# A change to a kernel

A Trainium2 kernel in raw Bass. Each change is traced through the code before it is run; then its result is given, and at the end why.

## The inputs

The reference program's inputs, by name, type and shape:

~~~text
x: float32 [128, 64, 128]
adj: float32 [64, 64]
L0_gnn_W1: float32 [128, 128]
L0_gnn_b1: float32 [128]
L0_gnn_W2: float32 [128, 128]
L0_gnn_b2: float32 [128]
L0_ffn_router_w: float32 [8, 128]
L0_ffn_w1: float32 [8, 341, 128]
L0_ffn_w2: float32 [8, 128, 341]
L0_ffn_w3: float32 [8, 341, 128]
L1_gnn_W1: float32 [256, 128]
L1_gnn_b1: float32 [256]
L1_gnn_g1: float32 [256]
L1_gnn_be1: float32 [256]
L1_gnn_W2: float32 [128, 256]
L1_gnn_b2: float32 [128]
L1_gnn_g2: float32 [128]
L1_gnn_be2: float32 [128]
L1_ffn_Wr: float32 [128, 8]
L1_ffn_W1s: float32 [128, 512]
L1_ffn_b1s: float32 [512]
L1_ffn_W2s: float32 [512, 128]
L1_ffn_b2s: float32 [128]
L1_ffn_W1p: float32 [8, 128, 512]
L1_ffn_b1p: float32 [8, 512]
L1_ffn_W2p: float32 [8, 512, 128]
L1_ffn_b2p: float32 [8, 128]
~~~

## The kernel

This version passes the check below. Parts that the changes do not touch are left out, as marked.

~~~python
import numpy as np
import concourse.bass as bass
from concourse import mybir
from contextlib import ExitStack
F32 = mybir.dt.float32
I32 = mybir.dt.int32
U32 = mybir.dt.uint32
ALU = mybir.AluOpType
ACT = mybir.ActivationFunctionType
AX = mybir.AxisListType
N = 64
P = 128
D = 128
STEPS = N - 2
HALF = N // 2
POINTS = (16, 28, 28)
MOST = max(POINTS)
PASSES = len(POINTS)
REFINE = 3
BIG = 1e15
ND, NP, NA = 12, 6, 5
LEVELS = 6
EARLY_SUMS = 108
SCALE_AT = 9
LATE_SUMS = 2 * N + 1 - EARLY_SUMS
C_ID = 0
C_ONE = C_ID + P
C_LOW = C_ONE + P
C_FLIP = C_LOW + N
C_PAIR = C_FLIP + N
C_GRID = C_PAIR + P
C_PT = C_GRID + POINTS[0]
C_DOWN = C_PT + MOST
C_J = C_DOWN + N
C_THR = C_J + 1
C_COLS = C_THR + N
def constants():
    c = np.zeros((P, C_COLS), np.float32)
    i = np.arange(P)
    c[:, C_ID:C_ID + P] = np.eye(P)
# ... lines 41 to 51 left out
    def __init__(self, eng, sem):
        self.eng, self.sem, self.n = eng, sem, 0
    def inc(self, ins):
        self.n += 1
        ins.then_inc(self.sem, 1)
        return self.n
    def chain(self, ins):
        self.eng.wait_ge(self.sem, self.inc(ins))
        return self.n
class Events:
    MADE = dict(
# ... lines 63 to 71 left out
    def __init__(self, S):
        self.sem = {name: S(f"eig_{engine}_event") for engine, names in self.MADE.items() for name in names}
        self.place = {name: i + 1 for names in self.MADE.values() for i, name in enumerate(names)}
    def on(self, name):
        return self.sem[name], 1
    def at(self, name):
        return self.sem[name], self.place[name]
def eig_memory(sb, wide):
    m = {}
    for name, shape in dict(
        A=[N, N], AT=[P, N], rowsum=[P, 4], dinv=[P, 4], dd=[P, N], L=[N, N], H=[N, N],
        Ah=[P, N], QT=[N, N], Q=[N, N], c=[N, 8], AI=[N, 2 * N],
        T=[N, N], QA=[N, N], B=[N, N], VR=[N, N], VRT=[N, N], hjunk=[N, N], SS=[N, N], VV=[N, N], YY=[N, N], F=[N, N],
        PA=[N, N], PAT=[N, N], PB=[N, N], PBT=[N, N], WA=[N, N], WB=[N, N], YTN=[N, N],
        TB=[P, N], EB=[P, N], NE2=[P, N], lim=[P, 8], xs=[P, MOST], RC=[P, MOST], cnt=[P, MOST], below=[N, P],
        JX=[P, MOST], SG=[P, 4 * MOST],
        TX1=[P, N], PV1=[P, N],
        PVC=[P, N], DM=[N, N], g=[N, N], g2=[N, N], onehot=[N, N], rf=[N, N], rb=[N, N], zf=[N, N], zb=[N, N],
        Z=[N, N], ZT=[N, N], sq=[N, N], zc=[N, 8],
        X=[N, N], XT=[N, N], R=[N, N], AX=[N, N], LD=[N, N], den=[N, N], num=[N, N], E0=[N, N], mask=[N, N], GR=[N, N], sq2=[N, N], den2=[N, N], inv=[N, N], NEB=[N, N], picks=[N, 2], chosen=[P, MOST],
        W=[N, N], sg=[N, 12], sc=[N, 24], UT2=[N, P],
    ).items():
        m[name] = sb("eg_" + name, shape)
    size = HALF * MOST
    m["picks"] = m["picks"].bitcast(U32)
# ... lines 97 to 102 left out
def at_step(k):
    trailing = N - 1 - k
    return trailing, trailing - 1
def tridiagonal_vector(nc, dve, S, E, C, m, ps):
    V, c, SS = nc.vector, m["c"], m["SS"]
    hd, hp, ha = S("hh_dve"), S("hh_pe"), S("hh_act")
    A = m["AI"][:, N:2 * N]
# ... lines 110 to 115 left out
        def done(n):
            dve.wait_ge(hd, k * ND + n)
# ... lines 118 to 150 left out
def tridiagonal_tensor(nc, pe, S, E, C, m, ps):
    T = nc.tensor
    hd, hp = S("hh_dve"), S("hh_pe")
    A = m["AI"][:, N:2 * N]
# ... lines 155 to 157 left out
        def from_column(out, rows, col, rhs):
            T.matmul(out, A[0:rows, col:col + 1].to_broadcast([rows, N]), rhs, start=True, stop=True).then_inc(hp, 1)
# ... lines 160 to 169 left out
def tridiagonal_scalar(nc, act, S, E, C, m, ps, t):
    F = nc.scalar
# ... lines 172 to 194 left out
def basis_tensor(nc, pe, S, E, C, m, ps):
    T = nc.tensor
# ... lines 197 to 233 left out
CHAIN = 2 + 4 * (HALF - 1)
def sect_at(p):
    return sum(CHAIN + (10 if n == 0 else 8 if n + 1 < PASSES else 6) for n in range(p))
def sections_vector(nc, dve, S, E, C, m, ps, t, rest):
    V = nc.vector
    TB, NE2, lim = m["TB"], m["NE2"], m["lim"]
    sect = S("sect_dve")
    for p, points in enumerate(POINTS):
        done = [sect_at(p)]
        TX, PV = m["TX"][p], m["PV"][p]
        xs, RC, JX, cnt = (m[n][:, 0:points] for n in ("xs", "RC", "JX", "cnt"))
        def link(ins):
            done[0] += 1
            ins.then_inc(sect, 1)
            dve.wait_ge(sect, done[0])
        places = C[:, C_PT:C_PT + points] if p else C[:, C_GRID:C_GRID + points]
        link(V.tensor_scalar(xs, places, lim[:, 4:5], lim[:, 3:4], ALU.mult, ALU.add))
        if p:
            dve.wait_ge(S("sect_sign"), p * HALF)
        link(V.tensor_tensor(TX, TB[:, 0:HALF].unsqueeze(2).to_broadcast([P, HALF, points]),
                             xs.unsqueeze(1).to_broadcast([P, HALF, points]), ALU.subtract))
        last = TX[:, 0, :]
        halves = (slice(0, points // 2), slice(points // 2, points))
        def step(ins):
            done[0] += 1
            ins.then_inc(sect, 1)
        for i in range(1, HALF):
# ... lines 261 to 269 left out
            if p == 1 and i == SCALE_AT:
                first_norm_scale(nc, dve, rest, S, E, t)
        dve.wait_ge(sect, done[0])
        link(V.reciprocal(RC[0:N, :], last[0:N, :]))
# ... lines 274 to 295 left out
def sections_scalar(nc, act, S, E, m, t):
    SG = m["SG"].rearrange("p (w q) -> p w q", w=4)
# ... lines 298 to 315 left out
def sections_tensor(nc, pe, S, E, C, m, ps):
    T = nc.tensor
    pair = C[:, C_PAIR:C_PAIR + P]
    SG = m["SG"].rearrange("p (w q) -> p w q", w=4)
# ... lines 320 to 334 left out
def eig_vector(nc, dve, S, E, C, m, ps, t, rest):
    UB, UTB, AHB = t["UB"], t["UTB"], t["AHB"]
    V = nc.vector
# ... lines 338 to 340 left out
    A, AT = m["A"], m["AT"]
# ... lines 342 to 386 left out
    SS, AI, F = m["SS"], m["AI"], m["F"]
# ... lines 388 to 417 left out
    ch(V.tensor_scalar(lim[:, 4:5], lim[:, 2:3], 2.0 / (N * POINTS[0] + 1), None, ALU.mult))
    sections_vector(nc, dve, S, E, C, m, ps, t, rest)
    TX, PV, RC = m["TX1"], m["PV1"], m["RC"]
    points = POINTS[-1]
# ... lines 422 to 425 left out
    a = own.inc(V.copy_predicated(m["PICK"], m["chosen"].unsqueeze(1).to_broadcast([P, HALF - 1, points]),
                                  m["PV"][-1][:, 1:HALF, :]))
    V.scalar_tensor_tensor(out=m["JX"][:, 0:points], in0=m["xs"][:, 0:points], scalar=1.0, in1=RC[:, 0:points], op0=ALU.mult,
                           op1=ALU.mult, accum_out=lim[:, 6:7]).then_inc(*E.on("lam_ready"))
    dve.wait_ge(own.sem, a)
# ... lines 431 to 440 left out
    DF, DM, NEB = m["PVC"][0:N, :], m["DM"], m["NEB"]
# ... lines 442 to 467 left out
    Z = m["Z"]
# ... lines 469 to 478 left out
    cuts, after = slice(15, 48, 16), slice(16, 49, 16)
# ... lines 480 to 569 left out
def eig_tensor(nc, pe, S, E, C, m, ps):
    T = nc.tensor
    ident, ones, flip = C[0:N, C_ID:C_ID + N], C[0:N, C_ONE:C_ONE + P], C[0:N, C_FLIP:C_FLIP + N]
    twice = C[0:N, C_PAIR:C_PAIR + P]
    def mm(out, lhsT, rhs):
        return T.matmul(out, lhsT, rhs, start=True, stop=True)
# ... lines 576 to 616 left out
    pe.wait_ge(*E.at(f"x_ready{REFINE}"))
    mm(ps[0][0:N, 0:N], m["X"][:, :], m["Q"][:, :]).then_inc(*E.on("w_ready"))
    pe.wait_ge(*E.at("ut_ready"))
    mm(ps[1][:, 0:N], m["UT2"][:, :], ident).then_inc(*E.on("blocks_ready"))
    mm(ps[2][:, 0:N], twice, m["UT2"][:, 0:N]).then_inc(*E.on("turned_blocks_ready"))
def eig_pool(nc, pool, S, m):
    pool.wait_ge(S("sect_dve"), sect_at(1))
    nc.gpsimd.memset(m["PICK"], 0.0).then_inc(S("sect_blank"), 1)
def eig_scalar(nc, act, S, E, C, m, ps, t):
    act.wait_ge(S("const_in"), 16)
    act.wait_ge(*E.at("deg_ready"))
    act.wait_ge(S("eig_dve"), 1)
    nc.scalar.activation(m["c"][:, 2:4], m["c"][:, 0:2], ACT.Sqrt).then_inc(*E.on("deg_root"))
    tridiagonal_scalar(nc, act, S, E, C, m, ps, t)
    basis_scalar(nc, act, S, E, m, ps)
    sections_scalar(nc, act, S, E, m, t)
    act.wait_ge(*E.at("znorm2"))
    nc.scalar.activation(m["zc"][:, 3:4], m["zc"][:, 2:3], ACT.Sqrt).then_inc(*E.on("znorm"))
    act.wait_ge(*E.at("turned_blocks_ready"))
    nc.scalar.copy(t["UTB"][0:N, 0:N], ps[2][0:N, 0:N]).then_inc(S("ut_half"), 1)
    nc.scalar.copy(t["UTB"][N:P, N:P], ps[2][N:P, 0:N]).then_inc(*E.on("ut_blocks"))
TILES = 16
PAIRS = 4
TOK = PAIRS * P
E8 = 8
HID0 = 341
CH0 = [(0, 128), (128, 128), (256, 85)]
CH1 = 4
EPS = 1e-5
GQ = 8
GROUPS = N // GQ
GT = GQ // PAIRS
TS = 256
TOKENS = TILES * TOK
NT = (2 * TOKENS + E8 * (TS - 1)) // TS
CAP = TOKENS + TS
ROW = P + 2
NOWHERE = 1 << 20
WB = (2 * HID0 + 3 * P, 2 * CH1 * P + CH1)
WST = (WB[0], WB[1] + P)
WSH = 2 * CH1 * P + CH1 + P
CHUNKS = (3, CH1)
BLOCKS = 10
SPLIT = (True, True)
PURE = -(-(TOKENS - E8 * (TS - 1)) // TS)
FIRSTS = (TOKENS + E8 * (TS - 1)) // TS
EARLY = 54
RING = 18
EACH = 8
ZERO = E8 * CAP * ROW // (P * BLOCKS)
K_TRI = 0
K_W8 = K_TRI + P
K_RESET = K_W8 + E8 * GQ
K_CARRY = K_RESET + 2 * E8 * GQ
K_BASE = K_CARRY + E8
K_IOTA = K_BASE + E8
K_J = K_IOTA + 32
K_J256 = K_J + 1
K_R2 = K_J256 + 1
K_OFF = K_R2 + 2
K_COLS = K_OFF + E8
def route_constants():
    c = np.zeros((P, K_COLS), np.float32)
    i = np.arange(P)
    c[:, K_TRI:K_TRI + P] = i[:, None] < i[None, :]
    c[:, K_W8:K_W8 + E8 * GQ] = np.repeat(E8 - np.arange(E8), GQ)
    c[:, K_RESET:K_RESET + 2 * E8 * GQ] = np.tile(np.arange(GQ) > 0, 2 * E8)
    c[0, K_CARRY:K_CARRY + E8] = CAP * np.arange(E8)
    c[:, K_BASE:K_BASE + E8] = CAP * np.arange(E8)
    c[:, K_IOTA:K_IOTA + 32] = TS * np.arange(32)
    c[:, K_J] = i
    c[:, K_J256] = TS * i
    c[:, K_R2] = 2 * i
    c[:, K_R2 + 1] = 2 * i + 1
    c[:, K_OFF:K_OFF + E8] = np.arange(E8)
    return c
SM = {}
def small_layout():
    at = 0
    for name, n in dict(w1g0=P, w2g0=P, b1g0=1, wr0=E8, wr1=E8, w1g1=2 * P, b1g1=2, w2g1=2 * P, b2g1=1, g1=2, be1=2,
                        g2=1, be2=1, b2row=TOK).items():
        SM[name] = (at, at + n)
        at += n
    return at
SMALL = small_layout()
def group(ap):
    return ap.rearrange("p (e q) -> p q e", e=E8)
def by_expert(ap):
    return ap.rearrange("p (e q) -> p e q", q=GQ)
def per_q(ap):
    return ap.unsqueeze(2).to_broadcast([P, GQ, E8])
ROUTED = dict(lg=TILES, lg_free=GROUPS, carried=GROUPS, rank=GROUPS, slots=2 * GROUPS, shift=GROUPS, gap=GROUPS, exp=2 * GROUPS,
              picked=GROUPS, gates=GROUPS, total=1, limits=1, limit_row=1, first=1)
SENT = [16 * N if split else 32 * N for split in SPLIT]
def due(s, lag):
    g, rest = divmod(s - lag, GT)
    return [g] if rest == 0 and 0 <= g < GROUPS else []
class Router:
    def __init__(self, nc, S, K, t, ps, layer):
        self.nc, self.S, self.K, self.t, self.layer = nc, S, K, t, layer
        self.split = SPLIT[layer]
        self.ways = 2 if self.split else 1
        self.lg, self.rank = ps[5][:, 0:E8 * GQ], ps[7][:, 0:self.ways * E8 * GQ]
        self.total, self.limit = ps[5][:, 256:256 + self.ways * E8], ps[5][:, 272:272 + NT]
    def s(self, name):
        return self.S(f"route_{name}")
    def past(self, name, n):
        return ROUTED[name] * self.layer + n
    def logits(self, pe, tile, xT):
        g = tile // GT
        if tile % GT == 0 and g >= 1:
            pe.wait_ge(self.s("lg_free"), self.past("lg_free", g))
        for q in range(PAIRS):
            at = (tile % GT) * PAIRS + q
            ins = self.nc.tensor.matmul(group(self.lg)[:, at, :], xT[:, q * P:(q + 1) * P],
                                        self.t[f"wr{self.layer}"], start=True, stop=True)
        ins.then_inc(self.s("lg"), 1)
# ... lines 734 to 767 left out
    def marks(self):
        r = self.t["rt"]
        return r["o"] if self.split else r["s"]
    def exp(self, act, g):
        s, c = self.s, self.t["rc"]
        if self.layer == 0:
            act.wait_ge(s("shift"), self.past("shift", g + 1))
            self.nc.scalar.activation(self.t["rt"]["x"], self.t["rt"]["x"], ACT.Exp).then_inc(s("exp"), 1)
        act.wait_ge(s("gap"), self.past("gap", g + 1))
        self.nc.scalar.activation(c["e2"], c["d"], ACT.Exp).then_inc(s("exp"), 1)
    def count(self, pe, g):
        T, r = self.nc.tensor, self.t["rt"]
        ones = self.t["ones"]
        pe.wait_ge(self.s("picked"), self.past("picked", g + 1))
        if g >= 1:
            pe.wait_ge(self.s("slots"), self.past("slots", 2 * g))
        T.matmul(self.rank, self.K[:, K_TRI:K_TRI + P], self.marks(), start=True, stop=False)
        T.matmul(self.rank, ones, r["e"][:, 0:self.ways * E8 * GQ], start=False, stop=True).then_inc(self.s("rank"), 1)
# ... lines 786 to 798 left out
    def gates(self, dve, own, g):
# ... lines 800 to 809 left out
        own.chain(V.reciprocal(c["m1"], c["mx"]))
        V.tensor_copy(self.t["pay"][:, qs, P + 1], c["m1"]).then_inc(own.sem, 1); own.n += 1
        own.chain(V.tensor_tensor(self.t["gate2"][:, qs], c["m1"], c["e2"], ALU.mult))
        V.nop().then_inc(s("gates"), 1)
    def scatter(self, pool, g, xs, ready):
        pool.wait_ge(self.s("slots"), self.past("slots", 2 * (g + 1)))
        pool.wait_ge(self.s("gates"), self.past("gates", g + 1))
        ready(g)
        for q in range(g * GQ, (g + 1) * GQ):
            self.send(q, 0, xs).then_inc(self.s("sent"), 16)
    def mark_second(self, pool):
        self.all_sent(pool)
        self.nc.gpsimd.iota(self.t["payi"][:, :, P], pattern=[[1, N]], base=TOKENS, channel_multiplier=N
                            ).then_inc(self.s("marked"), 1)
        self.nc.gpsimd.tensor_copy(self.t["pay"][:, :, P + 1], self.t["gate2"]).then_inc(self.s("marked"), 1)
        pool.wait_ge(self.s("marked"), 2 * (self.layer + 1))
    def send(self, q, k, xs):
        return self.nc.gpsimd.indirect_dma_start(
            out=xs, out_offset=bass.IndirectOffsetOnAxis(ap=self.t["slot"][:, k, q:q + 1], axis=0),
            in_=self.t["pay"][:, q, :], in_offset=None, bounds_check=E8 * CAP - 1, oob_is_err=False)
    def all_sent(self, eng):
        eng.wait_ge(self.s("sent"), sum(SENT[:self.layer + 1]))
    def table(self, dve, own):
        V, K, c, S, s = self.nc.vector, self.K, self.t["rc"], self.S, self.s
# ... lines 834 to 838 left out
        def by_part(ap):
            return ap.rearrange("p (k e) -> p k e", e=E8)
        def each_part(ap):
            return ap.unsqueeze(1).to_broadcast([P, parts, E8])
# ... lines 843 to 883 left out
    def real_rows(self, dve, own):
        V, K, s = self.nc.vector, self.K, self.s
        dve.wait_ge(s("limit_row"), self.past("limit_row", 1))
        for h in range(2):
            own.chain(V.tensor_scalar(self.t["real"][:, :, h], self.limit, K[:, K_R2 + h:K_R2 + h + 1],
                                      None, ALU.is_gt))
    def second_slots(self, own, ahead, base, step, look):
        V, second = self.nc.vector, self.t["second"]
        look = look.rearrange("p (q e) -> p q e", e=E8)
        own.inc(V.tensor_copy(step[:, 0:1], ahead[:, 0:1]))
        own.inc(V.tensor_tensor(step[:, 1:E8], ahead[:, 1:E8], ahead[:, 0:E8 - 1], ALU.subtract))
        own.chain(V.tensor_tensor(look, second.unsqueeze(2).to_broadcast([P, N, E8]),
                                  base.unsqueeze(1).to_broadcast([P, N, E8]), ALU.is_ge))
        own.chain(V.tensor_tensor(look, look, step.unsqueeze(1).to_broadcast([P, N, E8]), ALU.mult))
        own.chain(V.tensor_reduce(self.t["after"], look, AX.X, ALU.add))
        V.tensor_tensor(self.t["slot"][:, 1, :], second, self.t["after"], ALU.add).then_inc(self.s("second"), 1)
    def sum_counts(self, pe):
        s = self.s
        pe.wait_ge(s("carried"), self.past("carried", GROUPS))
        self.nc.tensor.matmul(self.total, self.t["ones"], self.t["carry"][:, GROUPS, :], start=True,
                              stop=True).then_inc(s("total"), 1)
    def spread_limits(self, pe):
        s = self.s
        pe.wait_ge(s("limits"), self.past("limits", 1))
        self.nc.tensor.matmul(self.limit, self.t["ones"], self.t["tb"]["diag"][:, 0:NT], start=True,
                              stop=True).then_inc(s("limit_row"), 1)
def pairs(ap):
    return ap.rearrange("p (q d) -> p q d", q=PAIRS)
def norm_sums(V, dve, own, t, x, eps_sem):
    for q in range(PAIRS):
        n = own.inc(V.bn_stats(t["bn"][:, q, :], x[:, q, :]))
    dve.wait_ge(own.sem, n)
    for q in range(PAIRS):
        n = own.inc(V.bn_aggr(t["mv"][:, q, :], t["bn"][:, q, :]))
    dve.wait_ge(own.sem, n)
    V.tensor_scalar(t["sd"][:, 0, :], t["mv"][:, :, 1], EPS, None, ALU.add).then_inc(eps_sem, 1)
# ... lines 920 to 938 left out
def first_norm_root(nc, act, S, E, t):
    A, l = nc.scalar, t["l1"]
    act.wait_ge(S("l1_sq"), N)
    A.activation(l["var"], l["sq"], ACT.Copy, scale=1.0 / D, bias=EPS).then_inc(*E.on("l1_var"))
    act.wait_ge(*E.at("l1_var"))
    A.activation(l["root"], l["var"], ACT.Sqrt).then_inc(*E.on("l1_root"))
def first_norm_scale(nc, dve, own, S, E, t):
    V, l = nc.vector, t["l1"]
    dve.wait_ge(*E.at("l1_root"))
    own.chain(V.reciprocal(l["inv"], l["root"]))
    V.tensor_tensor(l["off"], l["nm"], l["inv"], ALU.mult).then_inc(*E.on("l1_scale"))
def first_norm_apply(nc, act, S, E, t, q):
    l = t["l1"]
    if q == 0:
        act.wait_ge(*E.at("l1_scale"))
    nc.scalar.activation(t["mixed"][:, q, 0:P], t["X"][:, q, :], ACT.Identity, bias=l["off"][:, q:q + 1],
                         scale=l["inv"][:, q:q + 1]).then_inc(S("l1_done"), 1)
A0_STEPS = TILES + 5
def gnn0_pe(nc, pe, S, E, t, ps, route):
    T = nc.tensor
    for s in range(A0_STEPS):
        if s < TILES:
# ... lines 961 to 968 left out
            for q in range(PAIRS):
                ins = T.matmul(ps[0][:, q * P:(q + 1) * P], t["mixed"][:, s * PAIRS + q, 0:P], t["UB"], start=True, stop=True)
            ins.then_inc(S("a0_agg"), 1)
        for g in due(s, GT + 4):
            route.count(pe, g)
# ... lines 974 to 981 left out
        if 3 <= s < TILES + 3:
# ... lines 983 to 985 left out
            for q in range(PAIRS):
                ins = T.transpose(ps[4][:, q * P:(q + 1) * P], t["pay"][:, (s - 3) * PAIRS + q, 0:P], t["ident"])
            ins.then_inc(S("a0_t"), 1)
        if s < TILES:
# ... lines 990 to 1001 left out
def gnn0_act(nc, act, S, t, ps, route):
    A = nc.scalar
    act.wait_ge(S("small_in"), 16)
    for s in range(A0_STEPS):
# ... lines 1006 to 1008 left out
        if s < TILES:
            act.wait_ge(S("a0_agg"), s + 1)
            if s >= 2:
                act.wait_ge(S("a0_h"), s - 1)
# ... lines 1013 to 1023 left out
        if s < TILES:
            act.wait_ge(S("a0_h"), s + 1)
            if s >= 2:
                act.wait_ge(S("a0_o"), s - 1)
            A.activation(t["gh"][s % 2], ps[1][:, :], ACT.Relu, bias=t["b1g0"]).then_inc(S("a0_gh"), 1)
        for g in due(s, GT + 3):
            route.exp(act, g)
def gnn0_dve(nc, dve, own, S, t, ps, route):
    V, X = nc.vector, t["X"]
    dve.wait_ge(S("a0_rows"), 1)
    V.tensor_copy(t["rows"], ps[6][:, 0:1]).then_inc(S("a0_rows_out"), 1)
    dve.wait_ge(S("cleared"), 16 * BLOCKS)
    for s in range(A0_STEPS):
        if 2 <= s < TILES + 2:
            T = s - 2
            dve.wait_ge(S("a0_root"), T + 1)
            own.chain(V.reciprocal(t["sd"][:, 2, :], t["sd"][:, 1, :]))
            for q in range(PAIRS):
                ins = V.tensor_scalar(t["pay"][:, T * PAIRS + q, 0:P], X[:, T * PAIRS + q, :], t["mv"][:, q, 0:1],
                                      t["sd"][:, 2, q:q + 1], ALU.subtract, ALU.mult)
            ins.then_inc(S("a0_xh2"), 1)
        for g in due(s, GT + 3):
            route.choose(dve, own, g)
        for g in due(s, GT + 4):
            route.place(dve, own, g)
            route.gates(dve, own, g)
        if 1 <= s <= TILES:
            T = s - 1
            xt = X[:, T * PAIRS:(T + 1) * PAIRS, :]
            dve.wait_ge(S("a0_out"), s)
            dve.wait_ge(S("a0_pre"), s)
            if T >= 1:
                dve.wait_ge(S("a0_xh2"), T)
            V.tensor_tensor(xt, xt, pairs(ps[3][:, :]), ALU.add).then_inc(S("a0_xadd"), 1)
            dve.wait_ge(S("a0_xadd"), T + 1)
            norm_sums(V, dve, own, t, xt, S("a0_var"))
def clear_rows(nc, pool, S, zeros, xs):
    nc.gpsimd.memset(zeros, 0.0).then_inc(S("zeros"), 1)
    pool.wait_ge(S("zeros"), 1)
    pool.wait_ge(S("x_in"), 32)
    blocks = xs.rearrange("r c -> (r c)").rearrange("(n p x) -> n p x", p=P, x=ZERO)
    for n in range(BLOCKS):
        pool.dma_start(blocks[n], zeros).then_inc(S("cleared"), 16)
    pool.wait_ge(S("cleared"), 16 * BLOCKS)
def mark_first(nc, pool, S, t, layer):
    nc.gpsimd.iota(t["payi"][:, :, P], pattern=[[1, N]], base=0, channel_multiplier=N).then_inc(S("ids"), 1)
    pool.wait_ge(S("ids"), layer + 1)
def gnn0_pool(nc, pool, S, t, route, xs):
    mark_first(nc, pool, S, t, 0)
    pool.wait_ge(S("a0_rows_out"), 1)
    pool.wait_ge(S("small_in"), 16)
    nc.gpsimd.tensor_scalar(t["b2mixed"], t["b2row"], t["rows"], None, ALU.mult).then_inc(S("a0_b2"), 1)
    pool.wait_ge(S("a0_b2"), 1)
    pool.wait_ge(S("l1_done"), N)
    for T in range(TILES):
        xt = t["X"][:, T * PAIRS:(T + 1) * PAIRS, :]
        nc.gpsimd.tensor_tensor(xt, xt, pairs(t["b2mixed"]), ALU.add).then_inc(S("a0_pre"), 1)
    def ready(g):
        pool.wait_ge(S("a0_xh2"), GT * (g + 1))
    for g in range(GROUPS):
        route.scatter(pool, g, xs, ready)
def uses(slot, ways):
    return len(range(slot, NT, ways))
FIRST_LAYER = dict(w=NT, t=NT, xt=NT, goal=NT, ys=NT, freed=NT - 3, up=3 * NT, hs=3 * NT, hh=3 * NT,
                   down=3 * NT)
FIRST_LAYER.update({f"xin{i}": 16 * uses(i, 4) for i in range(4)})
FIRST_LAYER.update({f"back{i}": 32 * uses(i, 3) for i in range(3)})
def experts_sp(nc, sp, S, t, route, xs, planes):
    layer = route.layer
    s = lambda n: S(f"tile_{n}")
    past = lambda name, n: FIRST_LAYER[name] * layer + n
    route.all_sent(sp)
    sp.wait_ge(S("route_first"), layer + 1)
    for j in range(NT):
        if route.split and j == PURE:
            sp.wait_ge(S("route_sent_second"), 16 * N * sum(SPLIT[:layer + 1]))
        at = sp.value_load(t["first"][j:j + 1, 0:1], min_val=0, max_val=E8 * CAP - TS)
        if j >= 4:
            sp.wait_ge(s("t"), past("t", j - 3))
            sp.wait_ge(s("goal"), past("goal", j - 3))
            sp.wait_ge(s("ys"), past("ys", j - 3))
        sp.dma_start(t["xin"][j % 4], xs[bass.ds(at, TS), :].rearrange("(p h) c -> p (h c)", h=2)
                     ).then_inc(s(f"xin{j % 4}"), 16)
        if EARLY <= j < EARLY + TILES:
            fetch_early(sp, S, t, planes, layer, j - EARLY)
def experts_pool(nc, pool, S, t, route, xs, planes):
    layer = route.layer
    s = lambda n: S(f"tile_{n}")
    past = lambda name, n: FIRST_LAYER[name] * layer + n
    def give_back(j):
        pool.wait_ge(s("goal"), past("goal", j + 1))
        if j >= 3:
            pool.wait_ge(s(f"back{j % 3}"), past(f"back{j % 3}", 32 * (j // 3)))
            pool.nop().then_inc(s("freed"), 1)
        pool.wait_ge(s("ys"), past("ys", j + 1))
        for h in range(2):
            nc.gpsimd.indirect_dma_start(
                out=planes, out_offset=bass.IndirectOffsetOnAxis(ap=t["goal"][:, j * 2 + h:j * 2 + h + 1], axis=0),
                in_=t["ysb"][j % RING][:, h, :], in_offset=None, bounds_check=2 * TOKENS - 1, oob_is_err=False,
            ).then_inc(s(f"back{j % 3}"), 16)
    j = 0
    if route.split:
        pool.wait_ge(S("route_second"), sum(SPLIT[:layer + 1]))
        route.mark_second(pool)
        for q in range(N):
            route.send(q, 1, xs).then_inc(S("route_sent_second"), 16)
            if q % EACH == EACH - 1:
                give_back(j)
                j += 1
    for j in range(j, NT):
        give_back(j)
def experts_dve(nc, dve, own, S, t, ps, route):
# ... lines 1136 to 1138 left out
    V, W = nc.vector, t["W"]
    def weights(j):
        expert = dve.value_load(t["expert"][j:j + 1, 0:1], min_val=0, max_val=E8 - 1)
        if j >= 2:
            dve.wait_ge(s("down"), past("down", CHUNKS[layer] * (j - 1)))
        if layer == 1:
            if j >= 2:
                dve.wait_ge(s("biased"), j - 1)
            V.tensor_copy(t["wst"][j % 2][:, WB[1]:WST[1]], t["b2p"][:, bass.ds(expert * P, P)]).then_inc(s("b2"), 1)
        V.tensor_copy(t["wst"][j % 2][:, 0:WB[layer]], W[:, bass.ds(expert * WB[layer], WB[layer])]).then_inc(s("w"), 1)
    def turned(j):
        dve.wait_ge(s(f"xin{j % 4}"), past(f"xin{j % 4}", 16 * (j // 4 + 1)))
        V.copy_predicated(t["goal"][:, 2 * j:2 * j + 2], t["real"][:, j, :],
                          t["xini"][j % 4].rearrange("p (h c) -> p h c", h=2)[:, :, P]).then_inc(s("goal"), 1)
        dve.wait_ge(s("t"), past("t", j + 1))
        if j >= 2:
            dve.wait_ge(s("down"), past("down", CHUNKS[layer] * (j - 1)))
        V.tensor_copy(t["xte"][j % 2], ps[6][:, 0:TS]).then_inc(s("xt"), 1)
# ... lines 1157 to 1198 left out
def experts_act(nc, act, S, t, ps, layer):
    s = lambda n: S(f"tile_{n}")
    past = lambda name, n: FIRST_LAYER[name] * layer + n
    A = nc.scalar
    n_c = CHUNKS[layer]
    for j in range(NT):
        for c in range(n_c):
            n = n_c * j + c
            act.wait_ge(s("up"), past("up", n + 1))
            if layer == 0:
                w = CH0[c][1]
                if j >= 1:
                    act.wait_ge(s("hh"), past("hh", n - 2))
                A.activation(t["hs"][c][0:w, :], ps[c][0:w, 0:TS], ACT.Silu).then_inc(s("hs"), 1)
            else:
                if j >= 1:
                    act.wait_ge(s("down"), past("down", n - 3))
                A.activation(t["hh"][c], ps[c][:, 0:TS], ACT.Gelu,
                             bias=t["wst"][j % 2][:, 2 * CH1 * P + c:2 * CH1 * P + c + 1]).then_inc(s("hh"), 1)
def experts_pe(nc, pe, S, t, ps, layer):
    s = lambda n: S(f"tile_{n}")
    past = lambda name, n: FIRST_LAYER[name] * layer + n
    T = nc.tensor
    n_c = CHUNKS[layer]
    def turn_in(j):
        pe.wait_ge(s(f"xin{j % 4}"), past(f"xin{j % 4}", 16 * (j // 4 + 1)))
        if j >= 1:
            pe.wait_ge(s("xt"), past("xt", j))
        for h in range(2):
            ins = T.transpose(ps[6][:, h * P:(h + 1) * P], t["xin"][j % 4][:, h * ROW:h * ROW + P], t["ident"])
        ins.then_inc(s("t"), 1)
    def up(j, c):
# ... lines 1231 to 1242 left out
    def down(j, c):
        n = CH0[c][1] if layer == 0 else P
        at = 2 * HID0 if layer == 0 else CH1 * P
        pe.wait_ge(s("hh"), past("hh", n_c * j + c + 1))
        if c == 0 and j >= 2:
            pe.wait_ge(s("ys"), past("ys", j - 1))
        for h in range(2):
            ins = T.matmul(ps[4 + j % 2][:, h * P:(h + 1) * P], t["hh"][c][0:n, h * P:(h + 1) * P],
                           t["wst"][j % 2][0:n, at + c * P:at + (c + 1) * P], start=(c == 0 and h == 0),
                           stop=(c == n_c - 1 and h == 1))
        ins.then_inc(s("down"), 1)
# ... lines 1254 to 1264 left out
def plane(planes, k, T):
    return planes.rearrange("(k p q) c -> k p q c", k=2, p=P)[k][:, T * PAIRS:(T + 1) * PAIRS, :]
def fetch_early(sp, S, t, planes, layer, T):
    if T == 0:
        sp.wait_ge(S("tile_freed"), FIRST_LAYER["freed"] * layer + FIRSTS)
    if T >= 4:
        sp.wait_ge(S("early_add"), TILES * layer + T - 3)
    sp.dma_start(t["yb"][T], plane(planes, 0, T)).then_inc(S(f"early{T % 4}"), 16)
def fetch_second(sp, S, t, planes, layer):
    sp.wait_ge(S("early_add"), TILES * (layer + 1))
    for w in range(3):
        sp.wait_ge(S(f"tile_back{w}"), 32 * uses(w, 3) * (layer + 1))
    for T in range(TILES):
        if T >= 8:
            sp.wait_ge(S("late_add"), TILES * layer + T - 7)
        sp.dma_start(t["yb"][T], plane(planes, 1, T)).then_inc(S(f"late{T % 8}"), 16)
def add_plane(V, dve, S, t, layer, T, name, lanes):
    xt = t["X"][:, T * PAIRS:(T + 1) * PAIRS, :]
    dve.wait_ge(S(f"{name}{T % lanes}"), 16 * (TILES // lanes * layer + T // lanes + 1))
    V.tensor_tensor(xt, xt, t["yb"][T], ALU.add).then_inc(S(f"{name}_add"), 1)
MIX_STEPS = TILES + 4
def mix_dve(nc, dve, own, S, t):
    V = nc.vector
    for s in range(MIX_STEPS):
# ... lines 1289 to 1291 left out
        if s >= 4:
            T = s - 4
# ... lines 1294 to 1305 left out
def mix_act(nc, act, S, t, ps):
    A = nc.scalar
    for s in range(MIX_STEPS):
# ... lines 1309 to 1311 left out
        if 2 <= s <= TILES + 1:
            T = s - 2
# ... lines 1314 to 1317 left out
        if 1 <= s <= TILES:
            T = s - 1
# ... lines 1320 to 1327 left out
        if 3 <= s <= TILES + 2:
            T = s - 3
# ... lines 1330 to 1333 left out
def mix_pe(nc, pe, S, t, ps):
    T = nc.tensor
# ... lines 1336 to 1351 left out
def batch_norm_dve(nc, dve, own, S, t, n, chunks, stats, gamma, beta, out):
    V = nc.vector
    dve.wait_ge(S(f"bn{n}_stats"), chunks * TILES)
    for c in range(chunks):
        own.chain(V.bn_aggr(t["bmv"][:, c, :], stats[:, c, :]))
    V.tensor_scalar(t["bsd"][:, 0:chunks], t["bmv"][:, 0:chunks, 1], EPS, None, ALU.add).then_inc(S(f"bn{n}_var"), 1)
    dve.wait_ge(S(f"bn{n}_root"), 1)
    own.chain(V.reciprocal(t["bsd"][:, 4:4 + chunks], t["bsd"][:, 2:2 + chunks]))
    own.chain(V.tensor_tensor(out[:, 0, :], t["bsd"][:, 4:4 + chunks], gamma, ALU.mult))
    own.chain(V.tensor_tensor(t["bsd"][:, 6:6 + chunks], t["bmv"][:, 0:chunks, 0], out[:, 0, :], ALU.mult))
    V.tensor_tensor(out[:, 1, :], beta, t["bsd"][:, 6:6 + chunks], ALU.subtract).then_inc(S(f"bn{n}_ready"), 1)
def batch_norm_act(nc, act, S, t, n, chunks):
    act.wait_ge(S(f"bn{n}_var"), 1)
    nc.scalar.activation(t["bsd"][:, 2:2 + chunks], t["bsd"][:, 0:chunks], ACT.Sqrt).then_inc(S(f"bn{n}_root"), 1)
def out_act(nc, act, S, t):
    act.wait_ge(S("bn1_ready"), 1)
    for T in range(TILES):
        if T >= 3:
            act.wait_ge(S("o_mm"), T - 2)
        for c in range(2):
            ins = nc.scalar.activation(t["hid"][T % 3][:, c, :], t["HP"][:, c, T * TOK:(T + 1) * TOK], ACT.Relu,
                                       bias=t["bn1"][:, 1, c:c + 1], scale=t["bn1"][:, 0, c:c + 1])
        ins.then_inc(S("o_hid"), 1)
def out_pe(nc, pe, S, t, ps):
    for T in range(TILES):
        pe.wait_ge(S("o_hid"), T + 1)
        if T >= 3:
            pe.wait_ge(S("o_out"), T - 2)
        for c in range(2):
            ins = nc.tensor.matmul(ps[T % 3][:, :], t["w2g1"][:, c * P:(c + 1) * P], t["hid"][T % 3][:, c, :],
                                   start=(c == 0), stop=(c == 1))
        ins.then_inc(S("o_mm"), 1)
def out_dve(nc, dve, S, t, ps):
    V = nc.vector
    for T in range(TILES):
        tk = slice(T * TOK, (T + 1) * TOK)
        dve.wait_ge(S("o_mm"), T + 1)
        V.tensor_scalar(t["OUT1"][:, tk], ps[T % 3][:, :], t["b2g1"], None, ALU.add).then_inc(S("o_out"), 1)
        dve.wait_ge(S("o_out"), T + 1)
        V.bn_stats(t["bno"][:, 0, T * 6:(T + 1) * 6], t["OUT1"][:, tk]).then_inc(S("bn2_stats"), 1)
A1_STEPS = TILES + 7
LAG = 6
RATE = 6
UNITS = 2 * CH1 * TILES
A1_STEPS = 3 + -(-UNITS // RATE)
PLACED = TILES + 3
def units(s):
    return range(max(0, RATE * (s - 3)), min(UNITS, max(0, RATE * (s - 2))))
def unit(n):
    i, k = divmod(n, 2 * CH1)
    return i, k, k in (0, 1, 3, 5), (0, 1, 0, 2, 1, 3, 2, 3)[k]
def gnn1_pe(nc, pe, S, t, ps, route):
    T = nc.tensor
    def up(i, c):
        n = CH1 * i + c
        if c == 0:
            pe.wait_ge(S("a1_xT"), i + 1)
        if n >= 2:
            pe.wait_ge(S("a1_hh"), n - 1)
        T.matmul(ps[2 + c % 2][:, :], t["WS"][:, c * P:(c + 1) * P], t["x1"][i], start=True,
                 stop=True).then_inc(S("a1_up"), 1)
    def down(i, c):
        pe.wait_ge(S("a1_hh"), CH1 * i + c + 1)
        if c == 0 and i >= 2:
            pe.wait_ge(S("a1_xsh"), i - 1)
        for q in range(PAIRS):
            ins = T.matmul(ps[4 + 2 * (i % 2)][:, q * P:(q + 1) * P], t["sh"][c][:, q * P:(q + 1) * P],
                           t["WS"][:, (CH1 + c) * P:(CH1 + c + 1) * P], start=(c == 0 and q == 0),
                           stop=(c == CH1 - 1 and q == PAIRS - 1))
        ins.then_inc(S("a1_down"), 1)
    def shared(n):
        i, k, rising, c = unit(n)
        if rising:
            up(i, c)
        else:
            down(i, c)
    pe.wait_ge(S("w1_in"), 32)
    for s in range(A1_STEPS):
# ... lines 1430 to 1445 left out
        if 2 <= s < TILES + 2:
# ... lines 1447 to 1450 left out
            for q in range(PAIRS):
                ins = T.transpose(ps[1][:, q * P:(q + 1) * P], t["pay"][:, i * PAIRS + q, 0:P], t["ident"])
            ins.then_inc(S("a1_t2"), 1)
        for n in todo[2:4]:
# ... lines 1455 to 1460 left out
def gnn1_act(nc, act, S, t, ps, route):
    A = nc.scalar
    def gelu(n):
        i, k, rising, c = unit(n)
        if not rising:
            return
        n = CH1 * i + c
        act.wait_ge(S("a1_up"), n + 1)
        if n >= CH1:
            act.wait_ge(S("a1_down"), n - CH1 + 1)
        A.activation(t["sh"][c], ps[2 + c % 2][:, :], ACT.Gelu,
                     bias=t["WS"][:, 2 * CH1 * P + c:2 * CH1 * P + c + 1]).then_inc(S("a1_hh"), 1)
# ... lines 1473 to 1489 left out
def gnn1_dve(nc, dve, own, S, t, ps, route):
    V, X = nc.vector, t["X"]
    def affine(T):
        if T >= 2:
            dve.wait_ge(S("a1_t1"), T - 1)
        V.tensor_scalar(t["mgm"][T % 2], t["OUT1"][:, T * TOK:(T + 1) * TOK], t["bn2"][:, 0, 0:1], t["bn2"][:, 1, 0:1],
                        ALU.mult, ALU.add).then_inc(S("a1_gm"), 1)
    def add_shared(i):
        xt = X[:, i * PAIRS:(i + 1) * PAIRS, :]
        dve.wait_ge(S("a1_xh"), i + 1)
        dve.wait_ge(S("a1_down"), CH1 * (i + 1))
        V.tensor_tensor(xt, xt, pairs(ps[4 + 2 * (i % 2)][:, :]), ALU.add).then_inc(S("a1_xsh"), 1)
    dve.wait_ge(S("bn2_ready"), 1)
    affine(0)
    for s in range(A1_STEPS):
        if s + 1 < TILES:
            affine(s + 1)
        if 1 <= s <= TILES:
            T = s - 1
            dve.wait_ge(S("a1_root"), s)
            own.chain(V.reciprocal(t["sd"][:, 2, :], t["sd"][:, 1, :]))
            for q in range(PAIRS):
                ins = V.tensor_scalar(t["pay"][:, T * PAIRS + q, 0:P], X[:, T * PAIRS + q, :], t["mv"][:, q, 0:1],
                                      t["sd"][:, 2, q:q + 1], ALU.subtract, ALU.mult)
            ins.then_inc(S("a1_xh"), 1)
# ... lines 1515 to 1542 left out
    for n in units(A1_STEPS - 1):
        i, k, rising, c = unit(n)
        if k == 2 * CH1 - 1:
            add_shared(i)
def gnn1_pool(nc, pool, S, t, route, xs):
    pool.wait_ge(S("bn2_ready"), 1)
    mark_first(nc, pool, S, t, 1)
    def ready(g):
        pool.wait_ge(S("a1_xh"), GT * (g + 1))
    for g in range(GROUPS):
        route.scatter(pool, g, xs, ready)
def last_dve(nc, dve, S, t):
    V = nc.vector
    for T in range(TILES):
        dve.wait_ge(S("early_add"), TILES + T + 1)
        add_plane(V, dve, S, t, 1, T, "late", 8)
def last_store(pool, S, t, out):
    for T in range(TILES):
        qs = slice(T * PAIRS, (T + 1) * PAIRS)
        pool.wait_ge(S("late_add"), TILES + T + 1)
        pool.dma_start(out[:, qs, :], t["X"][:, qs, :]).then_inc(S("stored"), 16)
    pool.wait_ge(S("stored"), 16 * TILES)
def build(nc, d, out, scratch):
    with ExitStack() as ctx:
        def sb(name, shape):
            return ctx.enter_context(nc.sbuf_tensor(name, shape, F32))
        sems = {}
        def S(name):
            if name not in sems:
                sems[name] = ctx.enter_context(nc.semaphore(name))
            return sems[name]
        xs, planes = scratch
        ps = [ctx.enter_context(nc.psum_tensor(f"bank{i}", [P, 512], F32)) for i in range(8)]
        C = sb("consts", [P, C_COLS])
        K = sb("kroute", [P, K_COLS])
        small = sb("small", [P, SMALL])
        X = sb("X", [P, N, D])
        U1 = sb("u1", [P, TOKENS])
        PAY = sb("pay", [P, 2 * N * ROW])
        W = sb("wreg", [P, E8 * WB[1] + WSH])
        assert E8 * WB[0] <= E8 * WB[1] + WSH
        work = sb("work", [P, 10 * TOK])
        t = dict(X=X, W=W, ident=C[:, C_ID:C_ID + P], ones=C[:, C_ONE:C_ONE + P])
        for name, (a, b) in SM.items():
            t[name] = small[:, a:b]
        for name in ("UB", "UTB", "AHB"):
            t[name] = sb(name, [P, P])[:, :]
        t["pay"], t["mixed"] = [PAY[:, k * N * ROW:(k + 1) * N * ROW].rearrange("p (q r) -> p q r", r=ROW) for k in range(2)]
        t["payi"] = PAY[:, :].bitcast(I32)[:, 0:N * ROW].rearrange("p (q r) -> p q r", r=ROW)
        t["HP"] = PAY[:, 0:2 * TOKENS].rearrange("p (c t) -> p c t", c=2)
        t["OUT1"] = U1[:, :]
        t["yb"] = [pairs(U1[:, T * TOK:(T + 1) * TOK]) for T in range(TILES)]
        t["WS"] = W[:, E8 * WB[1]:E8 * WB[1] + WSH]
        r = sb("rt", [P, 11 * E8 * GQ])
        t["rt"] = {n: r[:, k * E8 * GQ:(k + 1) * E8 * GQ] for k, n in enumerate(("a", "b", "x", "s", "lg", "o1", "o2"))}
        t["rt"].update({n: r[:, k * E8 * GQ:(k + 2) * E8 * GQ] for n, k in (("o", 5), ("i", 7), ("e", 9))})
        r = sb("rc", [P, 6 * GQ])
        t["rc"] = {n: r[:, k * GQ:(k + 1) * GQ] for k, n in enumerate(("m1", "m2", "mx", "d", "e2", "z"))}
        ways = [2 if split else 1 for split in SPLIT]
        carry = sb("carry", [P, sum(ways) * (GROUPS + 1) * E8])
        slot = ctx.enter_context(nc.sbuf_tensor("slot", [P, 2, 2, N], I32))
        ints = ctx.enter_context(nc.sbuf_tensor("ints", [P, 2, 2], I32))
        goal = ctx.enter_context(nc.sbuf_tensor("goal", [P, 2, 2 * NT], I32))
        real = ctx.enter_context(nc.sbuf_tensor("real", [P, 2, 2 * NT], U32))
        r = sb("tb", [P, 8 * 3 * E8 + P + 1])
        t["tb"] = {n: r[:, k * 3 * E8:(k + 1) * 3 * E8] for k, n in enumerate(("n", "k", "end", "start", "u", "m", "e", "f"))}
        t["tb"]["diag"] = r[:, 24 * E8:24 * E8 + P]
        t["tb"]["v"] = r[:, 24 * E8 + P:24 * E8 + P + 1]
        t["bn"], t["mv"], t["sd"] = sb("bn", [P, PAIRS, 6]), sb("mv", [P, PAIRS, 2]), sb("sd", [P, 3, PAIRS])
        nm = sb("norm", [P, 2, 2, PAIRS])
        t["norm"] = [nm[:, w, :, :] for w in range(2)]
        t["bnh"], t["bno"] = sb("bnh", [P, 2, TILES * 6]), sb("bno", [P, 1, TILES * 6])
        t["bmv"], t["bsd"], t["bn1"], t["bn2"] = sb("bmv", [P, 2, 2]), sb("bsd", [P, 8]), sb("bn1", [P, 2, 2]), sb("bn2", [P, 2, 1])
        at = [0]
        def room(region, n):
            at[0] += n
            return region[:, at[0] - n:at[0]]
        def take(n):
            return room(work, n)
        at[0] = N * ROW
        t["wst"] = [room(PAY, WST[1]) for _ in range(2)]
        xin = [room(PAY, 2 * ROW) for _ in range(4)]
        t["xin"], t["xini"] = xin, [a.bitcast(I32) for a in xin]
        for name, n in dict(xte=2, hh=4, hs=3).items():
            t[name] = [room(PAY, TS) for _ in range(n)]
        t["ysb"] = [work[:, k * TS:(k + 1) * TS].rearrange("p (h c) -> p h c", h=2) for k in range(RING)]
        t["yt"] = [room(PAY, TS).rearrange("p (h c) -> p h c", h=2) for _ in range(2)]
        t["b2p"] = room(PAY, E8 * P)
        at[0] = 0
        t["mxh"] = [pairs(take(TOK)) for _ in range(2)]
# ... lines 1633 to 1648 left out
        def piece(name, shape):
            w = shape[1]
            spot[0] += w
            return U1[0:shape[0], spot[0] - w:spot[0]]
        m = eig_memory(piece, work)
        assert spot[0] <= 13 * TOK, spot
        def layer_view(layer):
            v = dict(t)
            lo, w = sum(ways[:layer]), ways[layer]
            v["carry"] = carry[:, lo * (GROUPS + 1) * E8:(lo + w) * (GROUPS + 1) * E8].rearrange("p (g e) -> p g e", e=w * E8)
            v["slot"] = slot[:, layer, :, :]
            v["first"], v["expert"] = ints[:, layer, 0:1], ints[:, layer, 1:2]
            v["goal"] = goal[:, layer, :]
            v["real"] = real[:, layer, :].rearrange("p (j h) -> p j h", h=2)
            return v
        views = [layer_view(0), layer_view(1)]
        routes = [Router(nc, S, K, views[k], ps, k) for k in range(2)]
        E = Events(S)
        block = ctx.enter_context(nc.Block())
        @block.sync
        def _(sp):
            sp.dma_start(C[:, :], d["consts"]).then_inc(S("const_in"), 16)
            sp.dma_start(m["A"], d["adj"]).then_inc(S("adj_in"), 16)
            sp.dma_start(m["AT"][0:N, :], d["adjT"]).then_inc(S("adj_in"), 16)
            sp.dma_start(m["AT"][N:P, :], d["adjT"]).then_inc(S("adj_in"), 16)
            for h in range(2):
                sp.dma_start(X[h * N:(h + 1) * N, :, :],
                             d["x"].rearrange("(p two) n d -> two n p d", two=2)[h]).then_inc(S("x_in"), 16)
            sp.dma_start(small[:, :], d["small"]).then_inc(S("small_in"), 16)
            sp.dma_start(K[:, :], d["kroute"]).then_inc(S("kroute_in"), 16)
            sp.dma_start(W[:, 0:E8 * WB[0]], d["w0"]).then_inc(S("w0_in"), 16)
            experts_sp(nc, sp, S, views[0], routes[0], xs, planes[0])
            fetch_second(sp, S, t, planes[0], 0)
            sp.wait_ge(S("tile_w"), NT)
            sp.dma_start(W[:, 0:E8 * WB[1]], d["w1"]).then_inc(S("w1_in"), 16)
            sp.dma_start(t["WS"], d["ws"]).then_inc(S("w1_in"), 16)
            sp.wait_ge(S("o_hid"), TILES)
            sp.dma_start(t["b2p"], d["b2p"]).then_inc(S("b2p_in"), 16)
            experts_sp(nc, sp, S, views[1], routes[1], xs, planes[1])
            fetch_second(sp, S, t, planes[1], 1)
        @block.tensor
        def _(pe):
            eig_tensor(nc, pe, S, E, C, m, ps)
            pe.wait_ge(S("kroute_in"), 16)
            gnn0_pe(nc, pe, S, E, t, ps, routes[0])
            routes[0].sum_counts(pe)
            routes[0].spread_limits(pe)
            experts_pe(nc, pe, S, views[0], ps, 0)
            mix_pe(nc, pe, S, t, ps)
            out_pe(nc, pe, S, t, ps)
            gnn1_pe(nc, pe, S, t, ps, routes[1])
            experts_pe(nc, pe, S, views[1], ps, 1)
        @block.vector
        def _(dve):
            own = Count(dve, S("dve_own"))
            eig_vector(nc, dve, S, E, C, m, ps, t, own)
            dve.wait_ge(S("small_in"), 16)
            dve.wait_ge(S("kroute_in"), 16)
            for layer in range(2):
                w = 2 if SPLIT[layer] else 1
                own.chain(nc.vector.tensor_copy(views[layer]["carry"][:, 0, :].rearrange("p (k e) -> p k e", e=E8),
                                                K[:, K_CARRY:K_CARRY + E8].unsqueeze(1).to_broadcast([P, w, E8])))
            gnn0_dve(nc, dve, own, S, t, ps, routes[0])
            routes[0].table(dve, own)
            routes[0].real_rows(dve, own)
            experts_dve(nc, dve, own, S, views[0], ps, routes[0])
            mix_dve(nc, dve, own, S, t)
            batch_norm_dve(nc, dve, own, S, t, 1, 2, t["bnh"], t["g1"], t["be1"], t["bn1"])
            out_dve(nc, dve, S, t, ps)
            batch_norm_dve(nc, dve, own, S, t, 2, 1, t["bno"], t["g2"], t["be2"], t["bn2"])
            gnn1_dve(nc, dve, own, S, t, ps, routes[1])
            experts_dve(nc, dve, own, S, views[1], ps, routes[1])
            last_dve(nc, dve, S, t)
        @block.scalar
        def _(act):
            eig_scalar(nc, act, S, E, C, m, ps, t)
            gnn0_act(nc, act, S, t, ps, routes[0])
            experts_act(nc, act, S, views[0], ps, 0)
            mix_act(nc, act, S, t, ps)
            batch_norm_act(nc, act, S, t, 1, 2)
            out_act(nc, act, S, t)
            batch_norm_act(nc, act, S, t, 2, 1)
            gnn1_act(nc, act, S, t, ps, routes[1])
            experts_act(nc, act, S, views[1], ps, 1)
        @block.gpsimd
        def _(pool):
            clear_rows(nc, pool, S, PAY[:, 0:ZERO], xs)
            eig_pool(nc, pool, S, m)
            gnn0_pool(nc, pool, S, t, routes[0], xs)
            experts_pool(nc, pool, S, views[0], routes[0], xs, planes[0])
            pool.wait_ge(S("early_add"), TILES)
            for T in range(TILES):
                add_plane(nc.gpsimd, pool, S, t, 0, T, "late", 8)
            gnn1_pool(nc, pool, S, t, routes[1], xs)
            experts_pool(nc, pool, S, views[1], routes[1], xs, planes[1])
            last_store(pool, S, t, out)
def kernel(x, adj, L0_gnn_W1, L0_gnn_b1, L0_gnn_W2, L0_gnn_b2, L0_ffn_router_w, L0_ffn_w1, L0_ffn_w2, L0_ffn_w3,
           L1_gnn_W1, L1_gnn_b1, L1_gnn_g1, L1_gnn_be1, L1_gnn_W2, L1_gnn_b2, L1_gnn_g2, L1_gnn_be2,
           L1_ffn_Wr, L1_ffn_W1s, L1_ffn_b1s, L1_ffn_W2s, L1_ffn_b2s, L1_ffn_W1p, L1_ffn_b1p, L1_ffn_W2p, L1_ffn_b2p):
    import concourse.bacc as bacc
    from concourse.bass_utils import run_bass_kernel_spmd
    A = np.asarray
    def column(a, n=1):
        return A(a).reshape(n, P).T
    def rows(a):
        a = A(a)
        return a.reshape(-1, P, a.shape[-1]).transpose(1, 0, 2).reshape(P, -1)
    small = dict(
        w1g0=A(L0_gnn_W1), w2g0=A(L0_gnn_W2), b1g0=column(L0_gnn_b1), wr0=A(L0_ffn_router_w).T, wr1=A(L1_ffn_Wr),
        w1g1=A(L1_gnn_W1).T, b1g1=column(L1_gnn_b1, 2), w2g1=rows(A(L1_gnn_W2).T), b2g1=column(L1_gnn_b2),
        g1=column(L1_gnn_g1, 2), be1=column(L1_gnn_be1, 2), g2=column(L1_gnn_g2), be2=column(L1_gnn_be2),
        b2row=np.tile(A(L0_gnn_b2).reshape(1, P), (P, PAIRS)),
    )
    w0 = np.zeros((P, E8, WB[0]), np.float32)
    w0[:, :, 0:HID0] = A(L0_ffn_w1).transpose(2, 0, 1)
    w0[:, :, HID0:2 * HID0] = A(L0_ffn_w3).transpose(2, 0, 1)
    for c, (a, w) in enumerate(CH0):
        w0[0:w, :, 2 * HID0 + c * P:2 * HID0 + (c + 1) * P] = A(L0_ffn_w2)[:, :, a:a + w].transpose(2, 0, 1)
    w1 = np.zeros((P, E8, WB[1]), np.float32)
    w1[:, :, 0:CH1 * P] = A(L1_ffn_W1p).transpose(1, 0, 2)
    w1[:, :, CH1 * P:2 * CH1 * P] = A(L1_ffn_W2p).reshape(E8, CH1, P, P).transpose(2, 0, 1, 3).reshape(P, E8, CH1 * P)
    w1[:, :, 2 * CH1 * P:2 * CH1 * P + CH1] = A(L1_ffn_b1p).reshape(E8, CH1, P).transpose(2, 0, 1)
    ws = np.concatenate([A(L1_ffn_W1s), rows(L1_ffn_W2s), column(L1_ffn_b1s, CH1),
# ... lines 1772 to 1779 left out
    d = {k[3:]: nc.dram_tensor(k, v.shape, F32, kind="ExternalInput").ap() for k, v in arrays.items()}
    out = nc.dram_tensor("out", (N, P, D), F32, kind="ExternalOutput").ap()
    xs = nc.dram_tensor("rows", (E8 * CAP, ROW), F32).ap()
    planes = [nc.dram_tensor(f"planes{n}", (2 * TOKENS, D), F32).ap() for n in range(2)]
    build(nc, d, out.rearrange("q r d -> r q d"), (xs, planes))
    r = run_bass_kernel_spmd(nc, [arrays], core_ids=[0])
    return r.results[0]["out"].reshape(2 * N, N, D)
~~~

## The check

Each version is built for the chip and then run in the instruction-level simulator with its race detector on. The run must end, and the outputs must be finite and agree with the reference within bounds. A version can fail by a data race, a semaphore race, a deadlock, NaN or inf, wrong values, a read of memory that it has not written, or a refusal by the build. The simulator fills memory that was never written with NaN and refuses most reads of bytes that still belong to an earlier tile.

## Change 1, to the kernel above

~~~diff
--- before.py
+++ after.py
@@ -650,13 +650,13 @@
 TOKENS = TILES * TOK
 NT = (2 * TOKENS + E8 * (TS - 1)) // TS
 CAP = TOKENS + TS
-ROW = P + 2
+ROW = P + 16
 NOWHERE = 1 << 20
 WB = (2 * HID0 + 3 * P, 2 * CH1 * P + CH1)
 WST = (WB[0], WB[1] + P)
 WSH = 2 * CH1 * P + CH1 + P
 CHUNKS = (3, CH1)
-BLOCKS = 10
+BLOCKS = 11
 SPLIT = (True, True)
 PURE = -(-(TOKENS - E8 * (TS - 1)) // TS)
 FIRSTS = (TOKENS + E8 * (TS - 1)) // TS
@@ -664,6 +664,7 @@
 RING = 18
 EACH = 8
 ZERO = E8 * CAP * ROW // (P * BLOCKS)
+PAY_COLS = 16640
 K_TRI = 0
 K_W8 = K_TRI + P
 K_RESET = K_W8 + E8 * GQ
@@ -1069,7 +1070,6 @@
     nc.gpsimd.iota(t["payi"][:, :, P], pattern=[[1, N]], base=0, channel_multiplier=N).then_inc(S("ids"), 1)
     pool.wait_ge(S("ids"), layer + 1)
 def gnn0_pool(nc, pool, S, t, route, xs):
-    mark_first(nc, pool, S, t, 0)
     pool.wait_ge(S("a0_rows_out"), 1)
     pool.wait_ge(S("small_in"), 16)
     nc.gpsimd.tensor_scalar(t["b2mixed"], t["b2row"], t["rows"], None, ALU.mult).then_inc(S("a0_b2"), 1)
@@ -1078,6 +1078,8 @@
     for T in range(TILES):
         xt = t["X"][:, T * PAIRS:(T + 1) * PAIRS, :]
         nc.gpsimd.tensor_tensor(xt, xt, pairs(t["b2mixed"]), ALU.add).then_inc(S("a0_pre"), 1)
+    pool.wait_ge(S("a0_agg"), 2)
+    mark_first(nc, pool, S, t, 0)
     def ready(g):
         pool.wait_ge(S("a0_xh2"), GT * (g + 1))
     for g in range(GROUPS):
@@ -1578,7 +1580,7 @@
         small = sb("small", [P, SMALL])
         X = sb("X", [P, N, D])
         U1 = sb("u1", [P, TOKENS])
-        PAY = sb("pay", [P, 2 * N * ROW])
+        PAY = sb("pay", [P, PAY_COLS])
         W = sb("wreg", [P, E8 * WB[1] + WSH])
         assert E8 * WB[0] <= E8 * WB[1] + WSH
         work = sb("work", [P, 10 * TOK])
@@ -1587,7 +1589,8 @@
             t[name] = small[:, a:b]
         for name in ("UB", "UTB", "AHB"):
             t[name] = sb(name, [P, P])[:, :]
-        t["pay"], t["mixed"] = [PAY[:, k * N * ROW:(k + 1) * N * ROW].rearrange("p (q r) -> p q r", r=ROW) for k in range(2)]
+        t["pay"] = PAY[:, 0:N * ROW].rearrange("p (q r) -> p q r", r=ROW)
+        t["mixed"] = PAY[:, PAY_COLS - N * P:PAY_COLS].rearrange("p (q r) -> p q r", r=P)
         t["payi"] = PAY[:, :].bitcast(I32)[:, 0:N * ROW].rearrange("p (q r) -> p q r", r=ROW)
         t["HP"] = PAY[:, 0:2 * TOKENS].rearrange("p (c t) -> p c t", c=2)
         t["OUT1"] = U1[:, :]
~~~

### Trace

1. The hunks, in order.
- `ROW` goes from 130 to 144: `xs`, `pay`, `payi`, `xin`, `ZERO` and the `room(PAY, …)` offsets.
- `BLOCKS` goes from 10 to 11: `ZERO`, `cleared`.
- `PAY_COLS = 16640` is new.
- `mark_first` for layer 0 moves behind the `a0_pre` adds and a new wait `a0_agg >= 2`.
- `PAY` is allocated with `PAY_COLS` columns.
- `mixed` becomes the last `N * P` columns of `PAY`, with row pitch 128.

2. Sizes. The old `PAY` was 2·64·130 = 16640 columns, so `PAY` keeps its size; any other dependence on `ROW` would sit in lines left out. TOKENS = 8192, CAP = 8448. `ZERO` = 8·8448·144/(128·11) = 9732096/1408 = 6912 exactly, so the `(n p x)` rearrange gives n = 11. The waits on `cleared` are written `16 * BLOCKS` on both engines and become 176. `HP` takes 16384 ≤ 16640 columns.

3. Expert rooms. `at[0]` = 9216. WB[1] = 1028 and WST[1] = 1156, so `wst` takes 2312, `xin` 4·288 = 1152, `xte/hh/hs` 9·256 = 2304, `yt` 512, `b2p` 1024. The sum is 7304 and the end is 16520 ≤ 16640. Every room starts above `pay`, and `turn_in` and `turned` index through `ROW`, so they stay consistent.

4. The new overlap. `pay` covers 0..9215 and `mixed` covers 8448..16639, so 8448..9215 is shared. That is `mixed` rows 0..5 (768/128). On the `pay` side row 58 spans 8352..8495, so it is the last 48 columns of row 58 and rows 59..63 whole.

5. Does the moved iota overwrite `mixed` before it is read? It writes `payi[:, :, P]`; row 58 lands at 8480 (mixed row 0), row 63 at 9200 (mixed row 5). `gnn0_pe` reads `t["mixed"][:, s * PAIRS + q, 0:P]`: rows 0..3 at s = 0 and rows 4..7 at s = 1, with `ins.then_inc(S("a0_agg"), 1)` on the last matmul of each step. The Trainium skill, "TensorE: Matmul & The Clock Gate", states that matmuls end in program order. So `a0_agg >= 2` covers rows 0..7. The writers, `first_norm_apply`, are behind `pool.wait_ge(S("l1_done"), N)`. Other readers of `mixed`, if any, sit in lines left out. The printed reads are closed by the new wait.

6. Can the new wait deadlock? The `a0_pre` increments are issued before it. Agg at s = 1 needs nothing printed that follows the iota; `scatter` comes later and `mark_first` still waits on `ids` before it. Scatter start is delayed only. No cycle appears among the printed lines.

7. Vector writes to `pay` rows 58..63. Tile T = 14 (rows 56..59) and T = 15 wait `a0_root >= T + 1`, a count that follows tile T's statistics, which follow `a0_out >= T + 1`, the output of the chain starting from agg of that tile. The `gates` write of column P + 1 for group 7 runs at s = 20, after these. The intermediate waits are left out, but the data flow places these far behind agg 0 and 1.

8. Who writes the pad columns? `send` reads the whole row, `in_=self.t["pay"][:, q, :]`, now 144 columns. Columns 0..127 come from the vector `tensor_scalar`, 128 from the iota, 129 from `gates`. Columns 130..143 have no writer under the name `pay`. The only earlier writes are `memset(zeros, 0.0)` over `PAY[:, 0:ZERO]` and `mixed`.
- The memset covers 0..6911, which is 6912/144 = 48 rows exactly: rows 0..47.
- `mixed` covers 8448 upward: row 58's pad is 8482..8495, inside; rows 59..63 too.
- Row 48: pad at 7042..7055. Row 57: pad at 8338..8351. Both lie between 6912 and 8448.
In the passing version every one of the 130 columns had a writer, so the gap did not exist. `eig_memory` draws on `U1` and `work`, not `PAY`; `HP` is written only after layer 0's experts.

9. Following it. Groups 0..5 scatter rows 0..47 with zero pads. Group 6 sends q = 48..55: the first `send(48, 0, xs)` reads 14 columns per partition that no instruction has written, and so on to q = 57. This holds on every schedule. If the read were let through, NaN would land in the pad of `xs` and `xin`; the transposes read `h * ROW:h * ROW + P` and `goal` reads column P, so the printed compute never touches the pad, and the run could then pass.

10. Rows 58..63 pads read by the scatter were written by ScalarE as `mixed`; the pool's wait on `l1_done >= N` orders that read. In layer 1 the pads hold `HP` values, behind `bn2_ready` and `a1_xh`.

11. Weighing. Build, sizes, counts and the overlap close on printed lines. The one fault that is certain is the DMA read of unwritten SBUF in the pads of `pay` rows 48..57, first met at group 6 of layer 0's scatter. The check names a read of unwritten memory as a failure, so that is the forecast; the alternative is a pass, should a DMA that merely carries NaN go unflagged, with a NaN report on the transfer as a third possibility.

Verdict before the run: it reads memory that it has not written, or goes out of bounds (chance of passing: 24 in 100).

### Result

The version read memory that it had not written, or went out of bounds.

~~~text
RuntimeError: Attempt to read data for sbuf tensor pay (id: 11) accessed memory that's partially uninitialized
~~~

## Trying a fix

Steps 8 and 9 found it: `sbuf tensor pay (id: 11)` is `PAY`, and the partially uninitialized bytes fit the 14 pad columns of rows 48 to 57. The startup memset must also reach columns 6912 to 8447, where `mixed` begins, before any payload writer.

~~~diff
--- before.py
+++ after.py
@@ -1065,5 +1065,5 @@
     blocks = xs.rearrange("r c -> (r c)").rearrange("(n p x) -> n p x", p=P, x=ZERO)
     for n in range(BLOCKS):
-        pool.dma_start(blocks[n], zeros).then_inc(S("cleared"), 16)
+        pool.dma_start(blocks[n], zeros[:, 0:ZERO]).then_inc(S("cleared"), 16)
     pool.wait_ge(S("cleared"), 16 * BLOCKS)
 def mark_first(nc, pool, S, t, layer):
@@ -1736,5 +1736,5 @@
         @block.gpsimd
         def _(pool):
-            clear_rows(nc, pool, S, PAY[:, 0:ZERO], xs)
+            clear_rows(nc, pool, S, PAY[:, 0:PAY_COLS - N * P], xs)
             eig_pool(nc, pool, S, m)
             gnn0_pool(nc, pool, S, t, routes[0], xs)
~~~

The memset now covers 8448 columns, while each clearing DMA still sends 6912. It ends where `mixed` starts, so ScalarE's writes stay disjoint. Vector payload writes wait on `cleared`, which follows `zeros`; Pool has waited on both before scattering. No count or allocation changes. The remaining risk is a fault beyond the first read, such as a left-out use of the shared `pay` and `mixed` columns. Chance of passing: 85 in 100.

The patched version passed the check.

The pass bears out the cause: with 6912..8447 zeroed, the refusal is gone. The patch cures the unwritten read; by the printed code no result depends on the pads. "must also reach columns 6912 to 8447" is too strong: the last missing pad ends at 8351, and another ordered write before `send` would do. The clearing DMAs now wait for the wider memset. The patched version was not run on a chip.

## Why change 1 failed

The rule comes from the check: every byte that a DMA sends needs an earlier write, whether or not its receiver uses it. In the original kernel `ROW = P + 2` left `send` no column without a writer: `tensor_scalar`, the iota and `gates` filled the whole row. By the printed code the pads only travel into `xs` and `xin`, so a chip would likely be unharmed (not run).

The trace in hindsight. Steps 8 and 9 decided it: listing the writers of each of the 144 columns exposed the gap, and following it led to `send`, the only printed reader of those pads at that point.

The result settles the doubt of step 11: the simulator refuses a DMA read of unwritten bytes rather than carrying NaN. With the patched pass, it also bears out step 8's "only earlier writes", which rested partly on left-out lines, to this extent: some bytes read in 6912..8447 had no other write before the read. Steps 5 to 7 rested on left-out parts of `gnn0_pe` and `gnn0_act`, and step 10 on the unseen writers of `HP`. The patched version keeps the `pay`/`mixed` overlap and the `a0_agg` wait, and it passed, so the simulator raises nothing there; that settles nothing about the chip.

To carry over. When a row pitch is padded and a DMA moves the whole row, find a write, ordered before the DMA, for the pad columns of every row. Check in particular the rows whose pads lie between the end of an earlier memset and the start of an overlapping view.
